# Two attention layers with LoRA-expert feed-forward, interleaved over the batch

A Trainium2 kernel in Tile, and a series of changes to it. Each change is traced through the code, then its result is given.

Each `block(b)` generator runs layernorm, causal attention and a LoRA-expert feed-forward twice, for the shapes the code fits: D = 512 (NC = 4) and S = 256 (NT = 2). Up to `NSLOT` = 3 generators are advanced in turn, and each uses its own padded tiles `q_pad`, `k_pad` and `v_pad`, indexed by `slot * NT + t`. Attention makes two passes: the first computes masked scores with queries on partitions and stores the negated row maximum in column `HD` of `qp`, and the second computes transposed scores minus that maximum, exponentiates them into `pt`, and multiplies by `v_pad`, whose ones columns give the denominator. TensorE writes the PSUM tiles of `psw` and `psn`, VectorE and ScalarE evacuate them, and GpSimd works on SBUF tiles only. Tracked tile accesses order the engines, and a pool slot is reused only when every accessor of its earlier tile is done.

## The inputs

The reference program's inputs, by name, type and shape:

~~~text
L0_attn_a_x: float32 [8, 256, 512]
L0_attn_a_w_qkv: float32 [512, 768]
L0_attn_a_w_o: float32 [512, 512]
L0_attn_b_wq: float32 [512, 512]
L0_attn_b_wk: float32 [512, 128]
L0_attn_b_wv: float32 [512, 128]
L0_attn_b_wo: float32 [512, 512]
L0_ffn_gate_w: float32 [8, 512]
L0_ffn_base_w: float32 [512, 512]
L0_ffn_base_b: float32 [512]
L0_ffn_lora_A: float32 [8, 16, 512]
L0_ffn_lora_B: float32 [8, 512, 16]
~~~

## The kernel

This version passes the check below.

~~~python
from contextlib import ExitStack
import concourse.bass as bass
import concourse.tile as tile
from concourse import mybir
from concourse.masks import make_identity
from concourse._compat import with_exitstack
F32 = mybir.dt.float32
U32 = mybir.dt.uint32
AF = mybir.ActivationFunctionType
ALU = mybir.AluOpType
AX = mybir.AxisListType
P = 128
HD = 16
NH = 32
NKV = 8
QK = (NH + NKV) * HD
NE = 8
R = 16
MASKED = -3.0e38
LEAD = 9
NSLOT = 3
@with_exitstack
def hybrid_block_kernel(
    ctx: ExitStack,
    tc: tile.TileContext,
    x: bass.AP,
    wqkv_a: bass.AP,
    wo_a: bass.AP,
    wq_b: bass.AP,
    wk_b: bass.AP,
    wv_b: bass.AP,
    wo_b: bass.AP,
    gate_t: bass.AP,
    base_t: bass.AP,
    base_b: bass.AP,
    lora_a_t: bass.AP,
    lora_b: bass.AP,
    cos2: bass.AP,
    sin2: bass.AP,
    out: bass.AP,
):
    nc = tc.nc
    B, S, D = x.shape
    NT = S // P
    NC = D // P
    KV0 = NH * HD
    NQKV = KV0 + 2 * NKV * HD
    const = ctx.enter_context(tc.tile_pool(name="const", bufs=1))
    xp = ctx.enter_context(tc.tile_pool(name="xp", bufs=12))
    work = ctx.enter_context(tc.tile_pool(name="work", bufs=2))
    prob = ctx.enter_context(tc.tile_pool(name="prob", bufs=9))
    small = ctx.enter_context(tc.tile_pool(name="small", bufs=4))
    psw = ctx.enter_context(tc.tile_pool(name="psw", bufs=1, space=bass.MemoryType.PSUM))
    psn = ctx.enter_context(tc.tile_pool(name="psn", bufs=6, space=bass.MemoryType.PSUM))
    def load_x(b):
        tiles = []
        for t in range(NT):
            xt = xp.tile([P, D], F32, tag="x", name=f"x_{b}_{t}")
            nc.sync.dma_start(xt, x[b, t * P : (t + 1) * P, :])
            tiles.append(xt)
        return tiles
    x_in = {0: load_x(0)}
    def chunked(w):
        return w.rearrange("(c p) n -> p c n", p=P)
    wqkv_a_sb = const.tile([P, NC, NQKV], F32, name="wqkv_a_sb")
    nc.scalar.dma_start(wqkv_a_sb[:, 0:2, :], chunked(wqkv_a)[:, 0:2, :])
    nc.scalar.dma_start(wqkv_a_sb[:, 2:4, :], chunked(wqkv_a)[:, 2:4, :])
    cos_sb = const.tile([P, NT, HD], F32, name="cos_sb")
    nc.sync.dma_start(cos_sb, cos2.rearrange("(t p) d -> p t d", p=P))
    sin_sb = const.tile([P, NT, HD // 2, 2], F32, name="sin_sb")
    nc.sync.dma_start(
        sin_sb.rearrange("p t e o -> p t (e o)"), sin2.rearrange("(t p) d -> p t d", p=P)
    )
    wo_a_sb = const.tile([P, NC, D], F32, name="wo_a_sb")
    nc.sync.dma_start(wo_a_sb, chunked(wo_a))
    x_in[1] = load_x(1)
    gl_sb = const.tile([P, NC, NE + NE * R], F32, name="gl_sb")
    nc.sync.dma_start(gl_sb[:, :, 0:NE], chunked(gate_t))
    nc.sync.dma_start(gl_sb[:, :, NE:], chunked(lora_a_t))
    base_sb = const.tile([P, NC, D], F32, name="base_sb")
    nc.scalar.dma_start(base_sb, chunked(base_t))
    lora_b_sb = const.tile([P, D], F32, name="lora_b_sb")
    nc.sync.dma_start(lora_b_sb, lora_b)
    bias_sb = const.tile([P, D], F32, name="bias_sb")
    nc.sync.dma_start(bias_sb, base_b.partition_broadcast(P))
    wqkv_b_sb = const.tile([P, NC, NQKV], F32, name="wqkv_b_sb")
    nc.scalar.dma_start(wqkv_b_sb[:, :, 0:KV0], chunked(wq_b))
    nc.sync.dma_start(wqkv_b_sb[:, :, KV0:QK], chunked(wk_b))
    nc.sync.dma_start(wqkv_b_sb[:, :, QK:], chunked(wv_b))
    wo_b_sb = const.tile([P, NC, D], F32, name="wo_b_sb")
    nc.scalar.dma_start(wo_b_sb, chunked(wo_b))
    ident = const.tile([P, P], F32, name="ident")
    make_identity(nc, ident)
    neg_half = const.tile([P, 1], F32, name="neg_half")
    nc.gpsimd.memset(neg_half, -0.5)
    mask_sb = const.tile([P, P], F32, name="mask_sb")
    maskT_sb = const.tile([P, P], F32, name="maskT_sb")
    for m, sign in ((mask_sb, 1), (maskT_sb, -1)):
        nc.gpsimd.memset(m, 0.0)
        nc.gpsimd.affine_select(
            out=m, in_=m, compare_op=ALU.is_ge, fill=MASKED, base=0,
            pattern=[[-sign, P]], channel_multiplier=sign,
        )
    expert = const.tile([P, NE], F32, name="expert")
    nc.gpsimd.iota(
        expert, pattern=[[1, NE]], base=0, channel_multiplier=0,
        allow_small_or_imprecise_dtypes=True,
    )
    q_pad, k_pad, v_pad = [], [], []
    def make_pads(engine):
        for _ in range(NT):
            n = len(q_pad)
            qp = const.tile([P, 2, 4, 4, 32], F32, name=f"q_pad{n}")
            engine.memset(qp, 0.0)
            q_pad.append(qp)
            kp = const.tile([P, 2, 4, 32], F32, name=f"k_pad{n}")
            engine.memset(kp, 0.0)
            engine.memset(kp[:, :, :, HD : HD + 1], 1.0)
            k_pad.append(kp)
            vp = const.tile([P, NKV, 32], F32, name=f"v_pad{n}")
            engine.memset(vp, 1.0)
            v_pad.append(vp)
    def transposed(src, n, tag, evict, bufs=2):
        dst = work.tile([P, n, P], F32, tag=tag, name=tag, bufs=bufs)
        for c0 in range(0, n, 4):
            m = min(4, n - c0)
            ps = psn.tile([P, 512], F32, tag="n", name="ps_t")
            for c in range(m):
                nc.tensor.transpose(
                    ps[:, c * P : (c + 1) * P], src[:, (c0 + c) * P : (c0 + c + 1) * P], ident
                )
            evict(
                dst[:, c0 : c0 + m, :].rearrange("p c t -> p (c t)"), ps[:, 0 : m * P]
            )
        return dst
    def layernorm_t(xt):
        stats = small.tile([P, 6], F32, tag="stats", name="stats")
        nc.vector.bn_stats(stats, xt)
        mv = small.tile([P, 2], F32, tag="mv", name="mv")
        nc.vector.bn_aggr(mv, stats)
        veps = small.tile([P, 1], F32, tag="veps", name="veps")
        nc.vector.tensor_scalar_add(veps, mv[:, 1:2], 1e-5)
        rstd = small.tile([P, 1], F32, tag="rstd", name="rstd")
        nc.gpsimd.tensor_tensor(rstd, veps, neg_half, ALU.pow)
        xn = work.tile([P, D], F32, tag="xn", name="xn")
        nc.vector.tensor_scalar(xn, xt, mv[:, 0:1], rstd, ALU.subtract, ALU.mult)
        return transposed(xn, NC, "xnT", nc.scalar.copy)
    def attention(slot, xs, wqkv_sb, wo_sb, res):
        qTs, kT = [], work.tile([P, 2, NT, P], F32, tag="kT", name="kT", bufs=NSLOT)
        for t in range(NT):
            qp, kp, vp = q_pad[slot * NT + t], k_pad[slot * NT + t], v_pad[slot * NT + t]
            xnT = layernorm_t(xs[t])
            yield
            ps = psw.tile([P, 1024], F32, tag="w", name="ps_qkv")
            for lo, hi in ((0, KV0), (KV0, NQKV)):
                for c in range(NC):
                    nc.tensor.matmul(
                        ps[:, lo:hi], xnT[:, c, :], wqkv_sb[:, c, lo:hi],
                        start=(c == 0), stop=(c == NC - 1),
                    )
            qk = ps[:, 0:QK].rearrange("p (h e o) -> p h e o", e=HD // 2, o=2)
            nhk = NH + NKV
            t1 = work.tile([P, nhk, HD], F32, tag="t1", name="t1", bufs=1)
            nc.vector.tensor_tensor(
                t1, ps[:, 0:QK].rearrange("p (h d) -> p h d", d=HD),
                cos_sb[:, t : t + 1, :].to_broadcast([P, nhk, HD]), ALU.mult,
            )
            t2 = work.tile([P, nhk, HD // 2, 2], F32, tag="t2", name="t2", bufs=1)
            for o in range(2):
                nc.vector.tensor_tensor(
                    t2[:, :, :, o], qk[:, :, :, 1 - o],
                    sin_sb[:, t : t + 1, :, o].to_broadcast([P, nhk, HD // 2]), ALU.mult,
                )
            nc.scalar.copy(
                vp[:, :, 0:HD], ps[:, QK:NQKV].rearrange("p (g d) -> p g d", d=HD)
            )
            t2f = t2.rearrange("p h e o -> p h (e o)")
            nc.gpsimd.tensor_tensor(
                qp[:, :, :, :, 0:HD].rearrange("p s j i d -> p i (s j) d"),
                t1[:, 0:NH, :].rearrange("p (i n) d -> p i n d", i=4),
                t2f[:, 0:NH, :].rearrange("p (i n) d -> p i n d", i=4), ALU.add,
            )
            nc.gpsimd.tensor_tensor(
                kp[:, :, :, 0:HD].rearrange("p s i d -> p i s d"),
                t1[:, NH:, :].rearrange("p (i s) d -> p i s d", i=4),
                t2f[:, NH:, :].rearrange("p (i s) d -> p i s d", i=4), ALU.add,
            )
            qf = qp.rearrange("p s j i d -> p (s j i d)")
            ps_k = psn.tile([P, 512], F32, tag="n", name="ps_k")
            for s in range(2):
                nc.tensor.transpose(
                    ps_k[:, s * P : (s + 1) * P], kp[:, s].rearrange("p i d -> p (i d)"), ident
                )
            nc.scalar.copy(kT[:, :, t, :], ps_k[:, 0 : 2 * P].rearrange("p (s k) -> p s k", s=2))
            qT1 = transposed(qf, 8, "qT1", nc.scalar.copy)
            yield
            nj = 4 // (t + 1)
            keys = (t + 1) * P
            for s in range(2):
                for j0 in range(0, 4, nj):
                    sc = [psn.tile([P, 512], F32, tag="n", name="ps_s1") for _ in range(4)]
                    scv = [z.rearrange("p (j k) -> p j k", j=nj) for z in sc]
                    for j in range(nj):
                        for i in range(4):
                            lo = 32 * i
                            nc.tensor.matmul(
                                scv[i][:, j, :],
                                qT1[lo : lo + HD, s * 4 + j0 + j, :],
                                kT[lo : lo + HD, s, 0 : t + 1, :].rearrange("p t k -> p (t k)"),
                                start=True, stop=True,
                            )
                    for i in range(4):
                        diag = scv[i][:, :, keys - P : keys]
                        nc.vector.tensor_tensor(
                            diag, diag, mask_sb.unsqueeze(1).to_broadcast([P, nj, P]), ALU.add
                        )
                        nc.vector.tensor_reduce(
                            qp[:, s, j0 : j0 + nj, i, HD], scv[i], AX.X, ALU.max, negate=True
                        )
                yield
            qTs.append(transposed(qf, 8, "qT2", nc.vector.tensor_copy, bufs=NSLOT * NT))
            yield
        for t in range(NT):
            on = work.tile([P, D], F32, tag="on", name="on")
            for s in range(2):
                pr = {}
                for k in range(t + 1):
                    sc = [psn.tile([P, 512], F32, tag="n", name="ps_s2") for _ in range(4)]
                    for i in range(4):
                        lo = 32 * i
                        nc.tensor.matmul(
                            sc[i],
                            kT[lo : lo + HD + 1, s, k, :],
                            qTs[t][lo : lo + HD + 1, 4 * s : 4 * s + 4, :].rearrange("p j q -> p (j q)"),
                            start=True, stop=True,
                        )
                    for i in range(4):
                        scv = sc[i].rearrange("p (j q) -> p j q", j=4)
                        if k == t:
                            nc.vector.tensor_tensor(
                                scv, scv, maskT_sb.unsqueeze(1).to_broadcast([P, 4, P]), ALU.add
                            )
                        pt = prob.tile([P, 4, P], F32, tag="pt", name="pt")
                        nc.scalar.activation(pt, scv, AF.Exp, scale=0.25)
                        pr[k, i] = pt
                yield
                pv = psn.tile([P, 512], F32, tag="n", name="ps_pv")
                for k in range(t + 1):
                    for i in range(4):
                        nc.tensor.matmul(
                            pv[32 * i : 32 * i + 32, :],
                            v_pad[slot * NT + k][:, 2 * i + s, :],
                            pr[k, i].rearrange("p j q -> p (j q)"),
                            start=(k == 0), stop=(k == t),
                        )
                oT = work.tile([P, 512], F32, tag="oT", name="oT")
                nc.vector.tensor_copy(oT, pv)
                ps_o = psn.tile([P, 512], F32, tag="n", name="ps_o")
                for j in range(4):
                    nc.tensor.transpose(
                        ps_o[:, j * P : (j + 1) * P], oT[:, j * P : (j + 1) * P], ident
                    )
                ov = ps_o.rearrange("p (j i d) -> p j i d", j=4, i=4)
                rec = small.tile([P, 4, 4], F32, tag="rec", name="rec")
                nc.vector.reciprocal(rec, ov[:, :, :, HD])
                for i in range(4):
                    h0 = (8 * i + 4 * s) * HD
                    nc.vector.tensor_tensor(
                        on[:, h0 : h0 + 4 * HD].rearrange("p (j d) -> p j d", j=4),
                        ov[:, :, i, 0:HD],
                        rec[:, :, i : i + 1].to_broadcast([P, 4, HD]), ALU.mult,
                    )
                yield
            onT = transposed(on, NC, "onT", nc.scalar.copy)
            po = psn.tile([P, 512], F32, tag="n", name="ps_wo")
            for c in range(NC):
                nc.tensor.matmul(
                    po, onT[:, c, :], wo_sb[:, c, :], start=(c == 0), stop=(c == NC - 1)
                )
            xo = xp.tile([P, D], F32, tag="x", name="x_attn")
            nc.vector.tensor_tensor(xo, po, xs[t], ALU.add)
            res.append(xo)
            yield
    def ffn(xs, res):
        for t in range(NT):
            yT = layernorm_t(xs[t])
            yield
            pg = psn.tile([P, 512], F32, tag="n", name="ps_gl")
            for c in range(NC):
                nc.tensor.matmul(
                    pg[:, 0 : NE + NE * R], yT[:, c, :], gl_sb[:, c, :],
                    start=(c == 0), stop=(c == NC - 1),
                )
            pb = psn.tile([P, 512], F32, tag="n", name="ps_base")
            for c in range(NC):
                nc.tensor.matmul(pb, yT[:, c, :], base_sb[:, c, :], start=(c == 0), stop=False)
            xb = work.tile([P, D], F32, tag="xb", name="xb")
            nc.gpsimd.tensor_tensor(xb, xs[t], bias_sb, ALU.add)
            gl = work.tile([P, NE + NE * R], F32, tag="gl", name="gl")
            nc.scalar.copy(gl, pg[:, 0 : NE + NE * R])
            top = small.tile([P, 8], F32, tag="top", name="top")
            nc.vector.max(top, gl[:, 0:NE])
            idx = small.tile([P, 8], U32, tag="idx", name="idx")
            nc.vector.max_index(idx, top, gl[:, 0:NE])
            idf = small.tile([P, 2], F32, tag="idf", name="idf")
            nc.vector.tensor_copy(idf, idx[:, 0:2])
            w = small.tile([P, 4], F32, tag="w", name="w")
            nc.scalar.activation(w[:, 0:1], top[:, 0:1], AF.Exp, bias=top[:, 1:2], scale=-1.0)
            nc.vector.tensor_scalar(w[:, 1:2], w[:, 0:1], 1.0, 0.5, ALU.add, ALU.mult)
            nc.vector.reciprocal(w[:, 2:3], w[:, 1:2])
            nc.vector.tensor_tensor(w[:, 3:4], w[:, 0:1], w[:, 2:3], ALU.mult)
            wf = small.tile([P, 2, NE], F32, tag="wf", name="wf")
            for n in range(2):
                nc.vector.tensor_scalar(
                    wf[:, n, :], expert, idf[:, n : n + 1], w[:, 2 + n : 3 + n],
                    ALU.is_equal, ALU.mult,
                )
            we = small.tile([P, NE], F32, tag="we", name="we")
            nc.vector.tensor_tensor(we, wf[:, 0, :], wf[:, 1, :], ALU.add)
            lw = work.tile([P, NE, R], F32, tag="lw", name="lw")
            nc.vector.tensor_tensor(
                lw, gl[:, NE:].rearrange("p (e r) -> p e r", r=R),
                we.unsqueeze(2).to_broadcast([P, NE, R]), ALU.mult,
            )
            yield
            lwT = transposed(lw.rearrange("p e r -> p (e r)"), 1, "lwT", nc.scalar.copy)
            nc.tensor.matmul(pb, lwT[:, 0, :], lora_b_sb, start=False, stop=True)
            xo = xp.tile([P, D], F32, tag="x", name="x_ffn")
            nc.vector.tensor_tensor(xo, pb, xb, ALU.add)
            res.append(xo)
            yield
    def block(b):
        slot = b % NSLOT
        if b < NSLOT:
            make_pads(nc.vector if b == 0 else nc.gpsimd)
        xs = x_in.pop(b)
        if b + 1 < B and b + 1 not in x_in:
            x_in[b + 1] = load_x(b + 1)
        for n, (wqkv_sb, wo_sb) in enumerate(((wqkv_a_sb, wo_a_sb), (wqkv_b_sb, wo_b_sb))):
            res = []
            yield from attention(slot, xs, wqkv_sb, wo_sb, res)
            xs, res = res, []
            yield from ffn(xs, res)
            xs = res
        for t in range(NT):
            nc.sync.dma_start(out[b, t * P : (t + 1) * P, :], xs[t])
    waiting = [block(b) for b in range(B)]
    live, step = [], 0
    while live or waiting:
        if waiting and len(live) < NSLOT and step >= 0:
            live.append(waiting.pop(0))
            step = -LEAD
        step += 1
        for z in list(live):
            try:
                next(z)
            except StopIteration:
                live.remove(z)
def _rope_tables(seq):
    import numpy as np
    inv = 1.0 / np.power(np.float32(10000.0), np.arange(0, HD, 2, dtype=np.float32) / np.float32(HD))
    ang = np.arange(seq, dtype=np.float32)[:, None] * inv.astype(np.float32)[None, :]
    ang = ang.astype(np.float64)
    c, s = np.cos(ang), np.sin(ang)
    cos2 = np.stack([c, c], axis=-1).reshape(seq, HD).astype(np.float32)
    sin2 = np.stack([-s, s], axis=-1).reshape(seq, HD).astype(np.float32)
    return cos2, sin2
def kernel(**inputs):
    import numpy as np
    import concourse.bacc as bacc
    from concourse.bass_utils import run_bass_kernel_spmd
    a = {k: np.asarray(v) for k, v in inputs.items()}
    x = a["L0_attn_a_x"]
    D = x.shape[2]
    cos2, sin2 = _rope_tables(x.shape[1])
    ins = {
        "x": x,
        "wqkv_a": a["L0_attn_a_w_qkv"],
        "wo_a": a["L0_attn_a_w_o"],
        "wq_b": a["L0_attn_b_wq"],
        "wk_b": a["L0_attn_b_wk"],
        "wv_b": a["L0_attn_b_wv"],
        "wo_b": a["L0_attn_b_wo"],
        "gate_t": a["L0_ffn_gate_w"].T,
        "base_t": a["L0_ffn_base_w"].T,
        "base_b": a["L0_ffn_base_b"],
        "lora_a_t": a["L0_ffn_lora_A"].reshape(NE * R, D).T,
        "lora_b": a["L0_ffn_lora_B"].transpose(0, 2, 1).reshape(NE * R, D),
        "cos2": cos2,
        "sin2": sin2,
    }
    nc = bacc.Bacc("TRN2", target_bir_lowering=False, num_devices=1)
    arrays, args = {}, []
    for name, v in ins.items():
        v = np.ascontiguousarray(v)
        arrays[f"in_{name}"] = v
        args.append(
            nc.dram_tensor(f"in_{name}", v.shape, mybir.dt.from_np(v.dtype), kind="ExternalInput").ap()
        )
    args.append(nc.dram_tensor("out_0", x.shape, F32, kind="ExternalOutput").ap())
    with tile.TileContext(nc) as tc:
        hybrid_block_kernel(tc, *args)
    r = run_bass_kernel_spmd(nc, [arrays], core_ids=[0])
    return r.results[0]["out_0"]
~~~

## The check

Each version is built for the chip and then run in the instruction-level simulator with its race detector on. The run must end, and the outputs must be finite and agree with the reference within bounds. A version can fail by a data race (a PSUM bank conflict among them), a semaphore race, a deadlock, NaN or inf, wrong values, a read of memory that it has not written, or a refusal by the build. The simulator fills memory that was never written with NaN and refuses most reads of bytes that still belong to an earlier tile. Tile gives a tile its slot at its first write; tiles of one tag take their slots in the order in which the code first writes them, while other ready work may be reordered; a deadlock over slots is found when the kernel is built.

## Change 1, to the kernel above

~~~diff
--- before.py
+++ after.py
@@ -94,32 +94,28 @@
     neg_half = const.tile([P, 1], F32, name="neg_half")
     nc.gpsimd.memset(neg_half, -0.5)
     mask_sb = const.tile([P, P], F32, name="mask_sb")
-    maskT_sb = const.tile([P, P], F32, name="maskT_sb")
-    for m, sign in ((mask_sb, 1), (maskT_sb, -1)):
-        nc.gpsimd.memset(m, 0.0)
-        nc.gpsimd.affine_select(
-            out=m, in_=m, compare_op=ALU.is_ge, fill=MASKED, base=0,
-            pattern=[[-sign, P]], channel_multiplier=sign,
-        )
+    nc.gpsimd.memset(mask_sb, 0.0)
+    nc.gpsimd.affine_select(
+        out=mask_sb, in_=mask_sb, compare_op=ALU.is_ge, fill=MASKED, base=0,
+        pattern=[[-1, P]], channel_multiplier=1,
+    )
     expert = const.tile([P, NE], F32, name="expert")
     nc.gpsimd.iota(
         expert, pattern=[[1, NE]], base=0, channel_multiplier=0,
         allow_small_or_imprecise_dtypes=True,
     )
     q_pad, k_pad, v_pad = [], [], []
-    def make_pads(engine):
-        for _ in range(NT):
-            n = len(q_pad)
-            qp = const.tile([P, 2, 4, 4, 32], F32, name=f"q_pad{n}")
-            engine.memset(qp, 0.0)
-            q_pad.append(qp)
-            kp = const.tile([P, 2, 4, 32], F32, name=f"k_pad{n}")
-            engine.memset(kp, 0.0)
-            engine.memset(kp[:, :, :, HD : HD + 1], 1.0)
-            k_pad.append(kp)
-            vp = const.tile([P, NKV, 32], F32, name=f"v_pad{n}")
-            engine.memset(vp, 1.0)
-            v_pad.append(vp)
+    for n in range(NSLOT * NT):
+        qp = const.tile([P, 2, 4, 4, 32], F32, name=f"q_pad{n}")
+        nc.gpsimd.memset(qp, 0.0)
+        q_pad.append(qp)
+        kp = const.tile([P, 2, 4, 32], F32, name=f"k_pad{n}")
+        nc.gpsimd.memset(kp, 0.0)
+        nc.gpsimd.memset(kp[:, :, :, HD : HD + 1], 1.0)
+        k_pad.append(kp)
+        vp = const.tile([P, NKV, 32], F32, name=f"v_pad{n}")
+        nc.gpsimd.memset(vp, 1.0)
+        v_pad.append(vp)
     def transposed(src, n, tag, evict, bufs=2):
         dst = work.tile([P, n, P], F32, tag=tag, name=tag, bufs=bufs)
         for c0 in range(0, n, 4):
@@ -235,13 +231,15 @@
                             start=True, stop=True,
                         )
                     for i in range(4):
-                        scv = sc[i].rearrange("p (j q) -> p j q", j=4)
+                        pt = prob.tile([P, 4, P], F32, tag="pt", name="pt")
+                        nc.scalar.activation(
+                            pt, sc[i].rearrange("p (j q) -> p j q", j=4), AF.Exp, scale=0.25
+                        )
                         if k == t:
-                            nc.vector.tensor_tensor(
-                                scv, scv, maskT_sb.unsqueeze(1).to_broadcast([P, 4, P]), ALU.add
+                            nc.gpsimd.affine_select(
+                                out=pt, in_=pt, compare_op=ALU.is_ge, fill=0.0, base=0,
+                                pattern=[[0, 4], [1, P]], channel_multiplier=-1,
                             )
-                        pt = prob.tile([P, 4, P], F32, tag="pt", name="pt")
-                        nc.scalar.activation(pt, scv, AF.Exp, scale=0.25)
                         pr[k, i] = pt
                 yield
                 pv = psn.tile([P, 512], F32, tag="n", name="ps_pv")
@@ -331,8 +329,6 @@
             yield
     def block(b):
         slot = b % NSLOT
-        if b < NSLOT:
-            make_pads(nc.vector if b == 0 else nc.gpsimd)
         xs = x_in.pop(b)
         if b + 1 < B and b + 1 not in x_in:
             x_in[b + 1] = load_x(b + 1)
~~~

The change drops `maskT_sb` and zeroes the non-causal part of `pt` after the exponential with `affine_select`, and it fills all pad tiles up front on `nc.gpsimd` instead of in `make_pads`. Two things are to be checked: whether `affine_select` zeroes exactly the entries of `pt` whose key follows the query, whatever `AF.Exp` wrote there, and whether every pad indexed by `slot * NT + t` is filled before its first use.

The matmul into `sc[i]` has `kT[lo : lo + HD + 1, s, k, :]` as its stationary operand, so `pt` carries the key on its partition and (j, query) on its free axes. `pattern=[[0, 4], [1, P]]` with `base=0` and `channel_multiplier=-1` evaluates query − key for each of the 4 values of j. `ALU.is_ge` keeps entries with query ≥ key, and the others receive `fill=0.0`. That is a selection, not a product, so even a large finite exponential is replaced. For `k < t` every key precedes the query. The tracked accesses of `pt` put the select after `nc.scalar.activation` and before the `pv` matmul.

`for n in range(NSLOT * NT)` runs 6 times in the `bufs=1` pool with a distinct name per tile, before any `block(b)` is advanced. `slot` is 0 to 2 and `t` is 0 or 1, so `slot * NT + t` stays within 0 to 5. Later writes touch only columns `0:HD` and column `HD` of `qp`, and they depend on the memsets. The transposes and `v_pad` reads of all 32 columns therefore find written bytes.

Verdict: it passes the check.

Result: the version passed the check.

## Change 2, to the kernel above

~~~diff
--- before.py
+++ after.py
@@ -94,13 +94,11 @@
     neg_half = const.tile([P, 1], F32, name="neg_half")
     nc.gpsimd.memset(neg_half, -0.5)
     mask_sb = const.tile([P, P], F32, name="mask_sb")
-    maskT_sb = const.tile([P, P], F32, name="maskT_sb")
-    for m, sign in ((mask_sb, 1), (maskT_sb, -1)):
-        nc.gpsimd.memset(m, 0.0)
-        nc.gpsimd.affine_select(
-            out=m, in_=m, compare_op=ALU.is_ge, fill=MASKED, base=0,
-            pattern=[[-sign, P]], channel_multiplier=sign,
-        )
+    nc.gpsimd.memset(mask_sb, 0.0)
+    nc.gpsimd.affine_select(
+        out=mask_sb, in_=mask_sb, compare_op=ALU.is_ge, fill=MASKED, base=0,
+        pattern=[[-1, P]], channel_multiplier=1,
+    )
     expert = const.tile([P, NE], F32, name="expert")
     nc.gpsimd.iota(
         expert, pattern=[[1, NE]], base=0, channel_multiplier=0,
@@ -165,7 +163,7 @@
                 t1, ps[:, 0:QK].rearrange("p (h d) -> p h d", d=HD),
                 cos_sb[:, t : t + 1, :].to_broadcast([P, nhk, HD]), ALU.mult,
             )
-            t2 = work.tile([P, nhk, HD // 2, 2], F32, tag="t2", name="t2", bufs=1)
+            t2 = work.tile([P, nhk, HD // 2, 2], F32, tag="t2", name="t2")
             for o in range(2):
                 nc.vector.tensor_tensor(
                     t2[:, :, :, o], qk[:, :, :, 1 - o],
@@ -235,13 +233,15 @@
                             start=True, stop=True,
                         )
                     for i in range(4):
-                        scv = sc[i].rearrange("p (j q) -> p j q", j=4)
+                        pt = prob.tile([P, 4, P], F32, tag="pt", name="pt")
+                        nc.scalar.activation(
+                            pt, sc[i].rearrange("p (j q) -> p j q", j=4), AF.Exp, scale=0.25
+                        )
                         if k == t:
-                            nc.vector.tensor_tensor(
-                                scv, scv, maskT_sb.unsqueeze(1).to_broadcast([P, 4, P]), ALU.add
+                            nc.gpsimd.affine_select(
+                                out=pt, in_=pt, compare_op=ALU.is_ge, fill=0.0, base=0,
+                                pattern=[[0, 4], [1, P]], channel_multiplier=-1,
                             )
-                        pt = prob.tile([P, 4, P], F32, tag="pt", name="pt")
-                        nc.scalar.activation(pt, scv, AF.Exp, scale=0.25)
                         pr[k, i] = pt
                 yield
                 pv = psn.tile([P, 512], F32, tag="n", name="ps_pv")
~~~

The change drops `maskT_sb`, masks `pt` after the exponential with `affine_select` on `nc.gpsimd`, and gives `t2` the two buffers that are the default of `work`. Two things are to be checked: whether all pools together fit in a partition of SBUF with the second `t2` buffer and without `maskT_sb`, and whether `affine_select` keeps exactly the entries of `pt` whose key does not follow the query.

In `const`, the large weights with `lora_b_sb` and `bias_sb` take 52 KiB per partition, and the six sets of pads take 36. `gl_sb`, the rope tables, `ident`, `mask_sb`, `neg_half` and `expert` take 3.4375, with tiles padded to 32 bytes. That is 91.4375 KiB. `xp` adds 12 × 2 = 24.

`work` takes 72.5625 KiB with two `t2` buffers of 2.5 each. `prob` adds 9 × 2 = 18, and `small` adds 4 × 416 bytes, or 1.625. The sum is 207.625 KiB. The Trainium skill, "SBUF — State Buffer", gives 224 KiB less a 16 KiB descriptor scratch, which is 208, so all pools fit.

`kT` is the stationary operand of the second score matmul, so a partition of `pt` is a key and its last axis is a query. The pattern with `channel_multiplier=-1` computes query − key, with step 0 over the 4 values of j. `ALU.is_ge` keeps query ≥ key and writes 0.0 elsewhere, in place, before the dependent `pv` matmul reads it.

Verdict: it passes the check.

Result: the version passed the check.

## Change 3, on top of change 1

~~~diff
--- before.py
+++ after.py
@@ -48,7 +48,7 @@
     const = ctx.enter_context(tc.tile_pool(name="const", bufs=1))
     xp = ctx.enter_context(tc.tile_pool(name="xp", bufs=12))
     work = ctx.enter_context(tc.tile_pool(name="work", bufs=2))
-    prob = ctx.enter_context(tc.tile_pool(name="prob", bufs=9))
+    prob = ctx.enter_context(tc.tile_pool(name="prob", bufs=12))
     small = ctx.enter_context(tc.tile_pool(name="small", bufs=4))
     psw = ctx.enter_context(tc.tile_pool(name="psw", bufs=1, space=bass.MemoryType.PSUM))
     psn = ctx.enter_context(tc.tile_pool(name="psn", bufs=6, space=bass.MemoryType.PSUM))
~~~

The change raises the buffer count of the `prob` pool, which holds the `pt` tiles, from 9 to 12. Two things are to be checked: whether `const`, `xp`, `work`, `small` and the larger `prob` together fit in the usable bytes of an SBUF partition, and whether the `pt` and `psn` slots are always released without a circular wait among the interleaved blocks.

The pools open in the order `const`, `xp`, `work`, `prob`, `small`. Per partition, `const` holds 52 KiB of large weights, `lora_b_sb` and `bias_sb`, 36 KiB for the six sets of pads and 3.4375 KiB of small tiles, in all 91.4375. `xp` takes 12 × 2 = 24 KiB. `work` takes 70.0625, of which `qT2` alone is `NSLOT * NT` = 6 buffers of 4 KiB. These three make 185.5 KiB.

The Trainium skill, "SBUF — State Buffer", counts 224 KiB per partition less 16 KiB of DMA-descriptor scratch, which leaves 208. So about 22.5 KiB remain when `prob` is placed. One `pt` is `[P, 4, P]` in F32, or 4 × 128 × 4 bytes = 2 KiB, and 12 of them need 24 KiB. The pool does not fit, even before `small` asks for its own share.

The slots of `pt` raise no objection: first writes keep their code order within each tag, and a higher count only removes waits. The space for `prob` decides, and the build cannot place the pool.

Verdict: the build refuses it.

Result: the version was refused by the build.

~~~text
ValueError: Not enough space for pool "prob" with 24 kb per partition, max_allocated=0 in MemoryType.SB. There was 22.34375 kb per partition left
  Pool allocated at kernel.py:51
  line 398, in kernel: hybrid_block_kernel(tc, *args)
~~~

## Change 4, on top of change 1

~~~diff
--- before.py
+++ after.py
@@ -48,7 +48,7 @@
     const = ctx.enter_context(tc.tile_pool(name="const", bufs=1))
     xp = ctx.enter_context(tc.tile_pool(name="xp", bufs=12))
     work = ctx.enter_context(tc.tile_pool(name="work", bufs=2))
-    prob = ctx.enter_context(tc.tile_pool(name="prob", bufs=9))
+    prob = ctx.enter_context(tc.tile_pool(name="prob", bufs=12))
     small = ctx.enter_context(tc.tile_pool(name="small", bufs=4))
     psw = ctx.enter_context(tc.tile_pool(name="psw", bufs=1, space=bass.MemoryType.PSUM))
     psn = ctx.enter_context(tc.tile_pool(name="psn", bufs=6, space=bass.MemoryType.PSUM))
@@ -156,12 +156,12 @@
                     )
             qk = ps[:, 0:QK].rearrange("p (h e o) -> p h e o", e=HD // 2, o=2)
             nhk = NH + NKV
-            t1 = work.tile([P, nhk, HD], F32, tag="t1", name="t1", bufs=1)
+            t1 = work.tile([P, nhk, HD], F32, tag="t1", name="t1")
             nc.vector.tensor_tensor(
                 t1, ps[:, 0:QK].rearrange("p (h d) -> p h d", d=HD),
                 cos_sb[:, t : t + 1, :].to_broadcast([P, nhk, HD]), ALU.mult,
             )
-            t2 = work.tile([P, nhk, HD // 2, 2], F32, tag="t2", name="t2", bufs=1)
+            t2 = work.tile([P, nhk, HD // 2, 2], F32, tag="t2", name="t2")
             for o in range(2):
                 nc.vector.tensor_tensor(
                     t2[:, :, :, o], qk[:, :, :, 1 - o],
~~~

The change raises the buffer count of `prob` from 9 to 12 and gives `t1` and `t2` the two buffers that are the default of `work`. Two things are to be checked: whether all SBUF pools together fit in the usable bytes of a partition with the added `pt`, `t1` and `t2` buffers, and whether each `t1` and `t2` slot is rewritten only after both `nc.gpsimd.tensor_tensor` additions have read it.

One `t1` or `t2` tile is 40 × 16 × 4 bytes = 2.5 KiB per partition, so a second buffer of each adds 5 KiB to `work`, from 70.0625 to 75.0625 KiB. `const` holds 91.4375 KiB, of which 36 are pads and 52 are the large weights with `lora_b_sb` and `bias_sb`, and `xp` holds 12 × 2 = 24. The three come to 190.5 KiB. A partition has 224 KiB less 16 KiB of descriptor scratch, or 208, so about 17.5 KiB remain for `prob`. Twelve `pt` buffers of 2 KiB ask for 24 KiB, and the pool cannot be placed. The growth of `t1` and `t2` is a fault by itself, since 17.5 KiB is below the 18 KiB of nine `pt` buffers; it is met at the same pool.

`nc.vector` writes `t1` and `t2`, and the two `nc.gpsimd.tensor_tensor` additions into `qp` and `kp` read them. A slot's release depends on all of these accessors, so the next tile in it waits for both additions. The order holds, but the build ends at `prob`.

Verdict: the build refuses it.

Result: the version was refused by the build.

~~~text
ValueError: Not enough space for pool "prob" with 24 kb per partition, max_allocated=0 in MemoryType.SB. There was 17.34375 kb per partition left
  Pool allocated at kernel.py:51
  line 398, in kernel: hybrid_block_kernel(tc, *args)
~~~

## Change 5, to the kernel above

~~~diff
--- before.py
+++ after.py
@@ -48,7 +48,7 @@
     const = ctx.enter_context(tc.tile_pool(name="const", bufs=1))
     xp = ctx.enter_context(tc.tile_pool(name="xp", bufs=12))
     work = ctx.enter_context(tc.tile_pool(name="work", bufs=2))
-    prob = ctx.enter_context(tc.tile_pool(name="prob", bufs=9))
+    prob = ctx.enter_context(tc.tile_pool(name="prob", bufs=16))
     small = ctx.enter_context(tc.tile_pool(name="small", bufs=4))
     psw = ctx.enter_context(tc.tile_pool(name="psw", bufs=1, space=bass.MemoryType.PSUM))
     psn = ctx.enter_context(tc.tile_pool(name="psn", bufs=6, space=bass.MemoryType.PSUM))
~~~

The change raises the buffer count of the `prob` pool, from which the `pt` tiles come, from 9 to 16. Two things are to be checked: whether the `pt` tiles of interleaved blocks can always obtain slots without a circular wait against the `psn` tiles, and whether the 16 `pt` buffers fit in an SBUF partition beside `const`, `xp`, `work` and `small`.

For `t` = 1 one pass over `s` writes 2 × 4 = 8 `pt` tiles, and the `pv` matmuls after the `yield` read them and free their slots. Each `ps_s2` tile of `psn` is freed by the activation that writes its `pt`. First writes within a tag keep the code's order for any buffer count, so 16 slots only delete waits of a `pt` on an earlier one. The raise adds no edge to any circle of waits.

`const`, `xp` and `work` are opened before `prob`. `const` takes 91.9375 KiB per partition: 52 of large weights, `lora_b_sb` and `bias_sb`, 36 of pads, and 3.9375 of small tiles including both masks. `xp` takes 24 and `work` 70.0625, which makes 186. The Trainium skill, "SBUF — State Buffer", leaves 208 KiB of the 224 after the 16 KiB descriptor scratch, so about 22 remain. A `pt` of `[P, 4, P]` in F32 is 2 KiB, and 16 of them need 32. The pool `prob` exceeds the remainder by about 10 KiB, so the build cannot place it.

Verdict: the build refuses it.

Result: the version was refused by the build.

~~~text
ValueError: Not enough space for pool "prob" with 32 kb per partition, max_allocated=0 in MemoryType.SB. There was 21.84375 kb per partition left
  Pool allocated at kernel.py:51
  line 402, in kernel: hybrid_block_kernel(tc, *args)
~~~
